# A change to a kernel

A Trainium2 kernel in raw Bass. Each change is traced through the code before it is run; then its result is given, and at the end why.

## The inputs

From the reference program:

~~~python
kernel_name = 'mk_xattn_ffn_d1_seqx_r2_c2380f'
_drawn_inputs = setup_inputs
def setup_inputs(seed: int=0):
    np.random.seed(seed)
    _w = jnp.asarray
    def _rec_inputs():
        import jax
        import jax.numpy as jnp
        _rk = jax.random.key(seed)
        x = -0.0003929 + 0.9999 * jax.random.normal(jax.random.fold_in(_rk, 1), (8, 512, 2048), jnp.float32)
        _lenS = 512 - jax.random.randint(jax.random.fold_in(_rk, 7), (8,), 0, max(1, 512 // 4) + 1, jnp.int32)
        _lenS2 = 512 - jax.random.randint(jax.random.fold_in(_rk, 8), (8,), 0, max(1, 512 // 4) + 1, jnp.int32)
        _ctx_4096P = jax.random.normal(jax.random.fold_in(_rk, 11), (8, 16, 2048), jnp.float32)
        _ctx_4096c = jax.random.dirichlet(jax.random.fold_in(_rk, 511), 0.3 * jnp.ones((16,), jnp.float32), (8, 512))
        _ctx_4096t = jnp.einsum('bsk,bkd->bsd', _ctx_4096c, _ctx_4096P)
        _ctx_4096t = _ctx_4096t * jax.lax.rsqrt(jnp.mean(jnp.square(_ctx_4096t)) + 1e-12) * 0.953939
        ctx_4096 = 2.81802e-05 + 1.00001 * (_ctx_4096t + 0.3 * jax.random.normal(jax.random.fold_in(_rk, 611), (8, 512, 2048), jnp.float32))
        return (x, ctx_4096)
    x, ctx_4096 = _rec_inputs()
    def _L0_xattn_setup():
        import jax, jax.numpy as jnp
        import numpy as np
        EMB_DIM = 256
        HEADS = 8
        key = jax.random.key(seed)
        kq, kk, kv = jax.random.split(key, 3)
        B, C, N = (8, EMB_DIM, 2048)
        q = jax.random.normal(kq, (B, C, N), dtype=jnp.float32)
        k = jax.random.normal(kk, (B, C, N), dtype=jnp.float32)
        v = jax.random.normal(kv, (B, C, N), dtype=jnp.float32)
        return {'q': q, 'k': k, 'v': v}
    _L0_xattn_all = _L0_xattn_setup()
    _L0_xattn_in = {k: v for k, v in _L0_xattn_all.items() if k in ()}
    del _L0_xattn_all
    def _L0_ffn_setup():
        import jax, jax.numpy as jnp
        import numpy as np
        LORA_SCALE = 16.0 / jnp.sqrt(16.0)
        TOP_K = 2
        key = jax.random.key(seed)
        k1, k2, k3, k4 = jax.random.split(key, 4)
        B_, S, D, O, E, R = (4, 1024, 2048, 2048, 4, 16)
        x = jax.random.normal(k1, (B_, S, D), dtype=jnp.float32)
        router_w = jax.random.normal(k2, (E, D), dtype=jnp.float32) * 0.02
        A = jax.random.normal(k3, (E, R, D), dtype=jnp.float32) * 0.02
        B = jax.random.normal(k4, (O,), dtype=jnp.float32)
        B = jax.random.normal(k4, (E, O, R), dtype=jnp.float32) * 0.02
        return {'x': x, 'router_w': router_w, 'A': A, 'B': B}
    _L0_ffn_all = _L0_ffn_setup()
    _L0_ffn_in = {k: v for k, v in _L0_ffn_all.items() if k in ('router_w', 'A', 'B')}
    del _L0_ffn_all
    return {'x': x, 'ctx_4096': ctx_4096, 'L0_ffn_router_w': _L0_ffn_in['router_w'], 'L0_ffn_A': _L0_ffn_in['A'], 'L0_ffn_B': _L0_ffn_in['B']}
def setup_inputs(seed=0):
    import zlib
    import numpy as np
    out = dict(_drawn_inputs(seed))
    spreads = {}
    factors = {}
    for name, (base, spread) in spreads.items():
        noise = np.random.default_rng([zlib.crc32(name.encode()), seed]).standard_normal(out[name].shape)
        drawn = base * np.exp(spread * noise) if base else spread * noise
        out[name] = jnp.asarray(drawn.astype(out[name].dtype))
    for name, factor in factors.items():
        out[name] = (out[name] * factor).astype(out[name].dtype)
    return out
~~~

## The kernel

This version passes the check below. Parts that the changes do not touch are left out, as marked.

~~~python
from contextlib import ExitStack
import concourse.bass as bass
from concourse import mybir
P = 128
ALU = mybir.AluOpType
ACT = mybir.ActivationFunctionType
AX = mybir.AxisListType
F32 = mybir.dt.float32
F32R = mybir.dt.float32r
BF16 = mybir.dt.bfloat16
EPS = 1e-5
LORA_SCALE = 4.0
G = 4
CH = 4
NCH = G * CH
DH = 64
E = 4
R = 16
ER = E * R
NQ = ER + E + 1
COL_SUM = ER + E
COL_SQ = 72
COL_BEATS = 74
COL_RANK = COL_BEATS + 2 * E * E
COL_GREC = COL_RANK + E
COL_GSCALE = COL_GREC + 2
COL_MID = COL_GSCALE + 2
VW = P + 2
C_IDENT = 0
C_ONES = P
C_ORDER = 2 * P
C_HALF = 2 * P + 2 * E * E
C_WIDTH = C_HALF + 2
def after(eng, sem, value):
    if value > 0:
        eng.wait_ge(sem, value)
def xattn_lora_moe_kernel(nc, x, xt, ctxt, wt, bt, consts, out):
    N = x.shape[-1]
    NT = x.shape[0] * x.shape[1] // P
    NP = NT // 2
    W = N // G
# ... lines 42 to 44 left out
    FIRST = -8
    LAST = 4 * (NT - 1) + 29
    with ExitStack() as stack:
        def sb(name, shape, dt=F32):
            return stack.enter_context(nc.sbuf_tensor(name, shape, dt))
        def bank(name, shape=(P, 512)):
            return stack.enter_context(nc.psum_tensor(name, list(shape), F32))
        def sem(name):
            return stack.enter_context(nc.semaphore(name))
        ctx_sb = sb("ctx_sb", [P, 4, NCH // 2, VW, 2])
        ek_sb = sb("ek_sb", [P, 2, NCH, P])
        x_sb = sb("x_sb", [P, 4, N])
        y_sb = sb("y_sb", [P, 8, NCH, P])
        attnT = sb("attnT", [P, 4, W])
        sq_a = sb("sq_a", [P, 2, H2])
        sq_b = sb("sq_b", [P, H2])
        sq_sum = sb("sq_sum", [P, 2, P])
        junk = sb("junk", [P, N], BF16)
        max_n = sb("max_n", [P, 2, P])
        kmax = sb("kmax", [P, 2])
        kmax_row = sb("kmax_row", [P, 2, P])
        kv_sb = sb("kv_sb", [P, 2, DH + 2])
        rden = sb("rden", [P, 2, CH])
        rz = sb("rz", [P, 2])
        x_sum = sb("x_sum", [P, 4])
        negmean1 = sb("negmean1", [P, 4])
        x_sq = sb("x_sq", [P, 4])
        var1e = sb("var1e", [P, 4])
        rstd1 = sb("rstd1", [P, 4])
        nbias1 = sb("nbias1", [P, 4])
        negmean2 = sb("negmean2", [P, 2])
        ex2 = sb("ex2", [P, 2])
# ... lines 77 to 94 left out
        ident = cst[:, C_IDENT:C_IDENT + P]
        ones = cst[:, C_ONES:C_ONES + P]
        order_mask = cst[:, C_ORDER:C_ORDER + 2 * E * E]
        minus_half = cst[:, C_HALF:C_HALF + 1]
        b_rows = sq_a[:].rearrange("p h n -> p (h n)")
        kv_ps = [bank("kv_ps0"), bank("kv_ps1")]
        raw_ps = [bank("raw_ps0", (P, 2, 256)), bank("raw_ps1", (P, 2, 256))]
        num_ps = bank("num_ps", (P, 2, 512))
        delta_ps = bank("delta_ps")
        turn_ps = bank("turn_ps")
        ctx_landed = [sem(f"ctx_landed{i}") for i in range(4)]
        x_landed = [sem(f"x_landed{i}") for i in range(4)]
        y_landed = [sem(f"y_landed{i}") for i in range(8)]
        out_stored = [sem(f"out_stored{i}") for i in range(8)]
        last_stored = sem("last_stored")
        cst_landed = sem("cst_landed")
        w_landed = sem("w_landed")
        b_landed = sem("b_landed")
        maxT_done = sem("maxT_done")
        kmaxT_done = sem("kmaxT_done")
        kv_done = sem("kv_done")
        num_done = sem("num_done")
        raw_done = sem("raw_done")
        sq_done = sem("sq_done")
        sq_halved = sem("sq_halved")
        sq_folded = sem("sq_folded")
        sq_summed = sem("sq_summed")
        midT_done = sem("midT_done")
        delta_done = sem("delta_done")
        w_summed = sem("w_summed")
        tables_loaded = sem("tables_loaded")
        row_made = sem("row_made")
        x_summed = sem("x_summed")
        x_squared = sem("x_squared")
        ek_made = sem("ek_made")
        q_made = sem("q_made")
        sq_made = sem("sq_made")
        kv_copied = sem("kv_copied")
        gexp_made = sem("gexp_made")
        hi_made = sem("hi_made")
        w_mean_made = sem("w_mean_made")
        b_hi_made = sem("b_hi_made")
        max_made = sem("max_made")
        kmax_made = sem("kmax_made")
        negmean1_made = sem("negmean1_made")
        var1e_made = sem("var1e_made")
        nbias1_made = sem("nbias1_made")
        rz_made = sem("rz_made")
        rden_made = sem("rden_made")
        attn_made = sem("attn_made")
        out_made = sem("out_made")
        b_lo_made = sem("b_lo_made")
        negmean2_made = sem("negmean2_made")
# ... lines 148 to 168 left out
        rstd2_made = sem("rstd2_made")
        def tile_at(q, offset):
            t, g = divmod(q - offset, 4)
            return (t, g) if 0 <= t < NT else (None, g)
        def pair_at(q, offset):
            p, r = divmod(q - 4 - offset, 8)
            return p if r == 0 and 0 <= p < NP else None
        def delta_at(q):
            p, i = divmod(q - 21, 8)
            return (p, i) if 0 <= p < NP else (None, i)
        def chunks(g):
            return slice(g * CH, (g + 1) * CH)
        def cols(g):
            return slice(g * W, (g + 1) * W)
        def pair_slots(p):
            return slice(2 * (p % 4), 2 * (p % 4) + 2)
        block = stack.enter_context(nc.Block())
        @block.sync
        def _(sp):
            PIECES = 2
            CP = NCH // 2 // PIECES
            XW = N // PIECES
            YC = NCH // PIECES
            def load_ctx(t, k):
                c = slice(k * CP, (k + 1) * CP)
                sp.dma_start(ctx_sb[:, t % 4, c, :, :].rearrange("p a c b -> p a (c b)"),
                             ctxt[t][:, c, :, :].rearrange("p a c b -> p a (c b)")).then_inc(ctx_landed[t % 4], 16)
            def load_x(t, k):
                c = slice(k * XW, (k + 1) * XW)
                sp.dma_start(x_sb[:, t % 4, c], x_rows[t * P:(t + 1) * P, c]).then_inc(x_landed[t % 4], 16)
            def load_y(t, k):
                c = slice(k * YC, (k + 1) * YC)
                sp.dma_start(y_sb[:, t % 8, c, :], xt[t][:, c, :]).then_inc(y_landed[t % 8], 16)
            def store(t, k):
                c = slice(k * YC, (k + 1) * YC)
                sp.dma_start(out[t, :, c, :].rearrange("p j c -> p (j c)"),
                             y_sb[:, t % 8, c, :].rearrange("p j c -> p (j c)")).then_inc(out_stored[t % 8], 16)
            def store_last(i):
                c = slice(2 * i, 2 * i + 2)
                sp.dma_start(out[NT - 2:NT, :, c, :].rearrange("t p j c -> p t (j c)"),
                             y_sb[:, pair_slots(NP - 1), c, :].rearrange("p t j c -> p t (j c)")
                             ).then_inc(last_stored, 16)
            def whole(load, t):
                for k in range(PIECES):
                    load(t, k)
            def quarters_done(q, offset):
                return min(q - offset + 1, 4 * NT)
            sp.dma_start(cst[:], consts).then_inc(cst_landed, 16)
            whole(load_ctx, 0)
            whole(load_x, 0)
            whole(load_ctx, 1)
            sp.dma_start(w_sb[:], wt).then_inc(w_landed, 16)
            whole(load_x, 1)
            whole(load_ctx, 2)
            whole(load_y, 0)
            sp.dma_start(b_rows, bt).then_inc(b_landed, 16)
            whole(load_y, 1)
            whole(load_x, 2)
            whole(load_ctx, 3)
            STEP = 4 // PIECES
            for q in range(0, 4 * NT + 28, STEP):
                last = q + STEP - 1
                p, r = divmod(q - 26, 8)
                if 0 <= p < NP - 1:
                    t, k = 2 * p + r // STEP % 2, r // (2 * STEP)
                    after(sp, raw_done, quarters_done(q - 1, 7))
                    sp.wait_ge(out_made, 8 * p + 8 // PIECES * (k + 1))
                    store(t, k)
                t, r = divmod(q + 10, 4)
                if 3 <= t < NT:
                    after(sp, num_done, 4 * (t - 4) + r + STEP)
                    load_x(t, r // STEP)
                t, r = divmod(q, 4)
                if 2 <= t < NT:
                    after(sp, raw_done, quarters_done(q, 7))
                    if t >= 8:
                        sp.wait_ge(out_stored[t % 8], 16 * PIECES * (t // 8))
                    load_y(t, r // STEP)
                t, r = divmod(q + 16, 4)
                if t < NT:
                    sp.wait_ge(kv_done, 4 * (t - 4) + r + STEP)
                    load_ctx(t, r // STEP)
            for i in range(8):
                sp.wait_ge(out_made, 8 * (NP - 1) + i + 1)
                store_last(i)
            for k in range(8):
                uses = len(range(k, NT - 2, 8))
                sp.wait_ge(out_stored[k], 16 * PIECES * uses)
            sp.wait_ge(last_stored, 16 * 8)
        @block.gpsimd
        def _(pool):
            def shift(t, g):
                if t is None:
                    return
                if g == 0:
                    pool.wait_ge(row_made, t + 1)
                after(pool, kv_done, 4 * (t - 2) + g + 1)
                pool.tensor_tensor(ek_sb[:, t % 2, chunks(g), :].rearrange("p (a b) c -> p a b c", b=2),
                                   ctx_sb[:, t % 4, 2 * g:2 * g + 2, 1:P + 1, :].rearrange("p a c b -> p a b c"),
                                   kmax_row[:, t % 2, :].unsqueeze(1).unsqueeze(1).to_broadcast([P, 2, 2, P]),
                                   ALU.subtract).then_inc(shifted, 1)
            def add_x(t, g):
                if t is None:
                    return
                if g == 0:
                    pool.wait_ge(y_landed[t % 8], 32 * (t // 8 + 1))
                pool.wait_ge(attn_made, 4 * t + g + 1)
                y = y_sb[:, t % 8, chunks(g), :].rearrange("p j c -> p (j c)")
                pool.tensor_tensor(y, attnT[:, g, :], y, ALU.add).then_inc(x1_made, 1)
            def root1(q):
                t, g = tile_at(q, 0)
                if t is None or g:
                    return
                i = t % 4
                pool.wait_ge(var1e_made, t + 1)
                pool.tensor_tensor(rstd1[:, i:i + 1], var1e[:, i:i + 1], minus_half, ALU.pow).then_inc(rstd1_made, 1)
            def root2(q):
                p = pair_at(q, 13)
                if p is None:
                    return
                pool.wait_ge(negmean2_made, p + 1)
                pool.tensor_tensor(mean_sq[:], negmean2[:], negmean2[:], ALU.mult).then_inc(mean_sq_made, 1)
                pool.wait_ge(ex2_made, p + 1)
                pool.wait_ge(mean_sq_made, p + 1)
                pool.tensor_tensor(var2e[:], ex2[:], mean_sq[:], ALU.subtract).then_inc(var2e_made, 1)
                pool.wait_ge(var2e_made, p + 1)
                pool.tensor_tensor(rstd2[:], var2e[:], minus_half.to_broadcast([P, 2]),
                                   ALU.pow).then_inc(rstd2_made, 1)
            pool.memset(kv_sb[:], 1.0).then_inc(kv_ones_made, 1)
            pool.wait_ge(cst_landed, 16)
            for q in range(FIRST, LAST + 1):
                root1(q)
# ... lines 301 to 304 left out
        def _(pe):
            def turn_max(q):
                t, g = tile_at(q, -4)
                if t is None or g:
                    return
                pe.wait_ge(max_made, 4 * t + 4)
                after(pe, row_made, t)
                pe.transpose(turn_ps[:, 0:P], max_n[:, t % 2, :], ident).then_inc(maxT_done, 1)
            def spread_kmax(q):
                t, g = tile_at(q, -3)
                if t is None or g:
                    return
                pe.wait_ge(kmax_made, t + 1)
                pe.transpose(turn_ps[:, P:2 * P], kmax[:, t % 2:t % 2 + 1].to_broadcast([P, P]),
                             ident).then_inc(kmaxT_done, 1)
            def kv(t, g):
                if t is None:
                    return
                if g == 0:
                    after(pe, kv_copied, t - 1)
                    after(pe, sq_summed, min(t - 2, NT))
                if g % 2 == 0:
                    pe.wait_ge(ek_made, 2 * t + g // 2 + 1)
                for j in range(g * CH, (g + 1) * CH):
                    for h in range(2):
                        d = slice(h * DH, (h + 1) * DH)
                        v = slice(h * (DH + 1), (h + 1) * (DH + 1))
                        mm = pe.matmul(kv_ps[t % 2][d, h:h + DH + 1], ek_sb[:, t % 2, j, d],
                                       ctx_sb[:, t % 4, j // 2, v, j % 2],
                                       start=(j == 0), stop=(j == NCH - 1), skip_group_check=True)
                mm.then_inc(kv_done, 1)
            def numerator(t, g):
                if t is None:
                    return
                if g == 0:
                    pe.wait_ge(kv_copied, t + 1)
                if g % 2 == 0:
                    pe.wait_ge(q_made, 2 * t + g // 2 + 1)
                after(pe, attn_made, 4 * t + g)
                for j in range(CH):
                    c = g * CH + j
                    for h in range(2):
                        d = slice(h * DH, (h + 1) * DH)
                        for half in range(2):
                            n = slice(half * DH, (half + 1) * DH)
                            mm = pe.matmul(num_ps[n, h, j * (DH + 1):(j + 1) * (DH + 1)],
                                           x_sb[d, t % 4, c * P + half * DH:c * P + (half + 1) * DH],
                                           kv_sb[d, t % 2, 0:DH + 1], start=True, stop=True, skip_group_check=True)
                mm.then_inc(num_done, 1)
            def project(t, g):
                if t is None:
                    return
                p, odd = divmod(t, 2)
                if g == 0:
                    after(pe, lo_made, p - 1)
                    if t == 0:
                        pe.wait_ge(w_centred, 1)
                pe.wait_ge(x1_made, 4 * t + g + 1)
                for j in range(g * CH, (g + 1) * CH):
                    for half in range(2):
                        c = slice(half * DH, (half + 1) * DH)
                        mm = pe.matmul(raw_ps[p % 2][c, odd, 0:NQ], y_sb[:, t % 8, j, c], w_sb[:, j, :],
                                       start=(odd == 0 and j == 0), stop=(j == NCH - 1), skip_group_check=True)
                mm.then_inc(raw_done, 1)
            def fold_squares(q):
                t, g = tile_at(q, 10)
                if t is None or g:
                    return
                pe.wait_ge(sq_halved, t + 1)
                after(pe, kv_copied, min(t + 2, NT))
                for k in range(2):
                    for s in range(4):
                        at = (4 * k + s) * P
                        mm = pe.matmul(kv_ps[(t + 1) % 2][32 * s:32 * s + 32, 2 * P:3 * P], ones[:, 0:32],
                                       sq_b[:, at:at + P], start=(k == 0), stop=(k == 1), skip_group_check=True)
                mm.then_inc(sq_folded, 1)
            def sum_squares(q):
                t, g = tile_at(q, 12)
                if t is None or g:
                    return
                p, odd = divmod(t, 2)
                pe.wait_ge(sq_summed, t + 1)
                pe.matmul(raw_ps[p % 2][:, odd, COL_SQ:COL_SQ + 2], sq_sum[:, t % 2, :], ones[:, 0:2],
                          start=False, stop=True, skip_group_check=True).then_inc(sq_done, 1)
            def turn_mid(q):
                p = pair_at(q, 15)
                if p is None:
                    return
                pe.wait_ge(mid_made, 2 * p + 2)
                for d in range(2):
                    pe.transpose(raw_ps[p % 2][:, d, COL_MID:COL_MID + P], mid[:, d, :], ident).then_inc(midT_done, 1)
            def delta(p, i):
                if p is None:
                    return
                if i == 0:
                    pe.wait_ge(lo_made, p + 1)
                    if p == 0:
                        pe.wait_ge(b_hi_made, 1)
                        pe.wait_ge(b_lo_made, 4)
                after(pe, out_made, 8 * p + i)
                for k in range(2):
                    j = 2 * i + k
                    to = delta_ps[:, k * 2 * P:(k + 1) * 2 * P]
                    pe.matmul(to, b_hi[:, j * P:(j + 1) * P], midT[:, p % 2, :], start=True, stop=False)
                    mm = pe.matmul(to, b_lo[:, j * P:(j + 1) * P], midT[:, p % 2, :], start=False, stop=True)
                mm.then_inc(delta_done, 1)
            def sum_w():
                pe.wait_ge(w_landed, 16)
                for j in range(NCH):
                    mm = pe.matmul(raw_ps[1][:, 0, 0:NQ], ones, w_sb[:, j, :], start=(j == 0), stop=(j == NCH - 1))
                mm.then_inc(w_summed, 1)
            pe.wait_ge(cst_landed, 16)
            for _ in range(40):
                pe.transpose(raw_ps[0][:, 0, 0:P], ident, ident)
            for q in range(FIRST, LAST + 1):
                delta(*delta_at(q))
                turn_max(q)
                spread_kmax(q)
                sum_squares(q)
                if q == 1:
                    sum_w()
                numerator(*tile_at(q, 5))
                kv(*tile_at(q, 0))
                project(*tile_at(q, 7))
                fold_squares(q)
                turn_mid(q)
        @block.scalar
        def _(act):
            def spread_row(t):
                if not 0 <= t < NT:
                    return
                act.wait_ge(kmaxT_done, t + 1)
                after(act, shifted, 4 * (t - 1))
                act.activation(kmax_row[:, t % 2, :], turn_ps[:, P:2 * P], ACT.Copy).then_inc(row_made, 1)
            def sum_x(t):
                if not 0 <= t < NT:
                    return
                act.wait_ge(x_landed[t % 4], 32 * (t // 4 + 1))
                after(act, x_squared, t)
                act.activation(junk[:], x_sb[:, t % 4, :], ACT.Copy,
                               accum_out=x_sum[:, t % 4:t % 4 + 1]).then_inc(x_summed, 1)
            def square_x(t):
                if not 0 <= t < NT:
                    return
                act.wait_ge(negmean1_made, t + 1)
                act.activation(junk[:], x_sb[:, t % 4, :], ACT.Square, bias=negmean1[:, t % 4:t % 4 + 1],
                               accum_out=x_sq[:, t % 4:t % 4 + 1]).then_inc(x_squared, 1)
            def keys(t, h):
                if not 0 <= t < NT:
                    return
                act.wait_ge(shifted, 4 * t + 2 * h + 2)
                k = ek_sb[:, t % 2, 8 * h:8 * h + 8, :].rearrange("p j c -> p (j c)")
                act.activation(k, k, ACT.Exp).then_inc(ek_made, 1)
            def queries(t, h):
                if not 0 <= t < NT:
                    return
                act.wait_ge(nbias1_made, t + 1)
                half = x_sb[:, t % 4, h * H2:(h + 1) * H2]
                act.activation(half, half, ACT.Exp, bias=nbias1[:, t % 4:t % 4 + 1],
                               scale=rstd1[:, t % 4:t % 4 + 1]).then_inc(q_made, 1)
            def square_x1(t, h):
                if not 0 <= t < NT:
                    return
                act.wait_ge(x1_made, 4 * t + 2 * h + 2)
                after(act, sq_folded, t if h else t - 1)
                if t == 0 and h == 0:
                    act.wait_ge(b_lo_made, 4)
                to = sq_b[:] if h else sq_a[:, t % 2, :]
                act.activation(to, y_sb[:, t % 8, 8 * h:8 * h + 8, :].rearrange("p j c -> p (j c)"),
                               ACT.Square).then_inc(sq_made, 1)
            def copy_kv(t):
                if not 0 <= t < NT:
                    return
                act.wait_ge(rz_made, 2 * t + 2)
                after(act, num_done, 4 * (t - 1))
                if t == 0:
                    act.wait_ge(kv_ones_made, 1)
                act.activation(kv_sb[:, t % 2, 0:DH], kv_ps[t % 2][:, 1:DH + 1], ACT.Copy,
                               scale=rz[:, t % 2:t % 2 + 1]).then_inc(kv_copied, 1)
            def copy_squares(t):
                if not 0 <= t < NT:
                    return
                act.wait_ge(sq_folded, t + 1)
                after(act, sq_done, t - 1)
                act.activation(sq_sum[:, t % 2, :], kv_ps[(t + 1) % 2][:, 2 * P:3 * P], ACT.Copy,
                               scale=1.0 / 32.0).then_inc(sq_summed, 1)
            def gate_exp(q):
                p = pair_at(q, 14)
                if p is None:
                    return
                act.wait_ge(rstd2_made, p + 1)
                act.wait_ge(below_made, p + 1)
                for d in range(2):
                    act.activation(gexp[:, d, :], below_max[:, d, :], ACT.Exp,
                                   scale=rstd2[:, d:d + 1]).then_inc(gexp_made, 1)
            def mid_high(q):
                p = pair_at(q, 16)
                if p is None:
                    return
                act.wait_ge(midT_done, 2 * p + 2)
                after(act, delta_done, 8 * (p - 1))
                act.activation(midT[:, p % 2, :].rearrange("p (d c) -> p d c", d=2),
                               raw_ps[p % 2][:, :, COL_MID:COL_MID + P], ACT.Copy).then_inc(hi_made, 1)
            act.wait_ge(cst_landed, 16)
            act.activation(junk[:, 0:P], ident, ACT.Exp).then_inc(tables_loaded, 1)
            act.wait_ge(tables_loaded, 1)
            for q in range(FIRST, LAST + 1):
                T, r = divmod(q, 4)
                if r == 0:
                    mid_high(q)
                    square_x1(T - 2, 0)
                    copy_kv(T - 1)
                    sum_x(T + 1)
                if r == 1:
                    spread_row(T + 1)
                    keys(T, 1)
                    square_x1(T - 2, 1)
                    queries(T - 1, 1)
                if r == 2:
                    gate_exp(q)
                    square_x(T + 1)
                if r == 3:
# ... lines 527 to 533 left out
                if q == 0:
                    act.wait_ge(b_landed, 16)
                    act.activation(b_hi[:], b_rows, ACT.Copy).then_inc(b_hi_made, 1)
        @block.vector
        def _(dve):
            def max_part(t, g):
                if t is None:
                    return
                if g == 0:
                    dve.wait_ge(ctx_landed[t % 4], 32 * (t // 4 + 1))
                    after(dve, maxT_done, t - 1)
                c = slice(g * 32, (g + 1) * 32)
                dve.tensor_reduce(max_n[:, t % 2, c], ctx_sb[:, t % 4, :, 1 + g * 32:33 + g * 32, :].rearrange("p a c b -> p c a b"), AX.XY,
                                  ALU.max).then_inc(max_made, 1)
            def max_whole(q):
                t, g = tile_at(q, -4)
                if t is None or g:
                    return
                dve.wait_ge(maxT_done, t + 1)
                after(dve, kmaxT_done, t - 1)
                dve.tensor_reduce(kmax[:, t % 2:t % 2 + 1], turn_ps[:, 0:P], AX.X, ALU.max).then_inc(kmax_made, 1)
            def ln1_mean(q):
                t, g = tile_at(q, -3)
                if t is None or g:
                    return
                dve.wait_ge(x_summed, t + 1)
                dve.tensor_scalar(negmean1[:, t % 4:t % 4 + 1], x_sum[:, t % 4:t % 4 + 1], -1.0 / N, None,
                                  ALU.mult).then_inc(negmean1_made, 1)
            def ln1_var(q):
                t, g = tile_at(q, -1)
                if t is None or g:
                    return
                dve.wait_ge(x_squared, t + 1)
                dve.tensor_scalar(var1e[:, t % 4:t % 4 + 1], x_sq[:, t % 4:t % 4 + 1], 1.0 / N, EPS, ALU.mult,
                                  ALU.add).then_inc(var1e_made, 1)
            def ln1_bias(q):
                t, g = tile_at(q, 1)
                if t is None or g:
                    return
                i = t % 4
                dve.wait_ge(rstd1_made, t + 1)
                dve.tensor_scalar(nbias1[:, i:i + 1], negmean1[:, i:i + 1], rstd1[:, i:i + 1], None,
                                  ALU.mult).then_inc(nbias1_made, 1)
            def halve_squares(q):
                t, g = tile_at(q, 10)
                if t is None or g:
                    return
                dve.wait_ge(sq_made, 2 * t + 2)
                dve.tensor_tensor(sq_b[:], sq_b[:], sq_a[:, t % 2, :], ALU.add).then_inc(sq_halved, 1)
            def kv_recip(q):
                t, g = tile_at(q, 4)
                if t is None or g:
                    return
                dve.wait_ge(kv_done, 4 * t + 4)
                after(dve, kv_copied, t - 1)
                for h in range(2):
                    d = slice(h * DH, (h + 1) * DH)
                    den = h * (DH + 1)
                    dve.reciprocal(rz[d, t % 2:t % 2 + 1], kv_ps[t % 2][d, den:den + 1]).then_inc(rz_made, 1)
            heads = num_ps[:, :, 0:4 * (DH + 1)].rearrange("p b (k w) -> p b k w", w=DH + 1)
            def normalise(t, g):
                if t is None:
                    return
                dve.wait_ge(num_done, 4 * t + g + 1)
                dve.reciprocal(rden[:], heads[:, :, :, DH]).then_inc(rden_made, 1)
                dve.wait_ge(rden_made, 4 * t + g + 1)
                after(dve, x1_made, 4 * (t - 1) + g + 1)
                dve.tensor_tensor(attnT[:, g, :].rearrange("p (k b d) -> p b k d", b=2, d=DH),
                                  heads[:, :, :, 0:DH], rden[:].unsqueeze(3).to_broadcast([P, 2, CH, DH]),
                                  ALU.mult).then_inc(attn_made, 1)
            def add_delta(p, i):
                if p is None:
                    return
                dve.wait_ge(delta_done, 8 * p + i + 1)
                y = y_sb[:, pair_slots(p), 2 * i:2 * i + 2, :]
                dve.tensor_tensor(y, delta_ps[:].rearrange("p (j t c) -> p t j c", j=2, t=2), y,
                                  ALU.add).then_inc(out_made, 1)
            def gate_centre(p):
                raw = raw_ps[p % 2]
                dve.wait_ge(raw_done, 8 * p + 8)
                dve.wait_ge(sq_done, 2 * p + 2)
                dve.tensor_scalar(negmean2[:], raw[:, :, COL_SUM], -1.0 / N, None, ALU.mult).then_inc(negmean2_made, 1)
                dve.tensor_scalar(ex2[:], raw[:, :, COL_SQ], 1.0 / N, EPS, ALU.mult, ALU.add).then_inc(ex2_made, 1)
            def gate_logits(p):
                lg = raw_ps[p % 2][:, :, ER:ER + E]
                dve.wait_ge(raw_done, 8 * p + 8)
                dve.tensor_copy(logits[:], lg).then_inc(logits_made, 1)
                dve.tensor_reduce(lmax[:], lg, AX.X, ALU.max).then_inc(lmax_made, 1)
            def gate_below(p):
                dve.wait_ge(lmax_made, p + 1)
                dve.tensor_tensor(below_max[:], raw_ps[p % 2][:, :, ER:ER + E],
                                  lmax[:].unsqueeze(2).to_broadcast([P, 2, E]), ALU.subtract).then_inc(below_made, 1)
            def centre_weights():
                dve.wait_ge(w_mean_made, 1)
                w = w_sb[:, :, 0:ER + E]
                dve.tensor_tensor(w, w, w_mean[:].unsqueeze(1).to_broadcast([P, NCH, ER + E]),
                                  ALU.subtract).then_inc(w_centred, 1)
            def beats(p):
                return raw_ps[p % 2][:, :, COL_BEATS:COL_BEATS + 2 * E * E].rearrange("p t (i j) -> p t i j", i=E)
            def gate_beats(p, part):
                dve.wait_ge(logits_made, p + 1)
                them = raw_ps[p % 2][:, :, ER:ER + E].unsqueeze(2).to_broadcast([P, 2, E, E])
                it = logits[:].unsqueeze(3).to_broadcast([P, 2, E, E])
                dve.tensor_tensor(beats(p)[:, :, :, part * E:(part + 1) * E], them, it,
                                  ALU.is_ge if part else ALU.is_gt).then_inc(beats_made, 1)
            def gate_mask(p):
                dve.wait_ge(beats_made, 2 * p + 2)
                dve.tensor_tensor(beats_m[:].rearrange("p t i j -> p t (i j)"),
                                  raw_ps[p % 2][:, :, COL_BEATS:COL_BEATS + 2 * E * E],
                                  order_mask.unsqueeze(1).to_broadcast([P, 2, 2 * E * E]),
                                  ALU.mult).then_inc(beats_masked, 1)
            def rank(p):
                return raw_ps[p % 2][:, :, COL_RANK:COL_RANK + E]
            def gate_rank(p):
                dve.wait_ge(beats_masked, p + 1)
                dve.tensor_reduce(rank(p), beats_m[:], AX.X, ALU.add).then_inc(rank_made, 1)
            def gate_select(p):
                dve.wait_ge(rank_made, p + 1)
                dve.wait_ge(gexp_made, 2 * p + 2)
                dve.scalar_tensor_tensor(out=gsel[:], in0=rank(p), scalar=2.0, in1=gexp[:], op0=ALU.is_lt,
                                         op1=ALU.mult).then_inc(gsel_made, 1)
            def gate_sum(p):
                dve.wait_ge(gsel_made, p + 1)
                dve.tensor_reduce(gsum[:], gsel[:], AX.X, ALU.add).then_inc(gsum_made, 1)
            def gate_scale(p):
                grec = raw_ps[p % 2][:, :, COL_GREC]
                gscale = raw_ps[p % 2][:, :, COL_GSCALE]
                dve.wait_ge(gsum_made, p + 1)
                dve.reciprocal(grec, gsum[:]).then_inc(grec_made, 1)
                dve.wait_ge(grec_made, p + 1)
                dve.scalar_tensor_tensor(out=gscale, in0=grec, scalar=LORA_SCALE, in1=rstd2[:], op0=ALU.mult,
                                         op1=ALU.mult).then_inc(gscale_made, 1)
                dve.wait_ge(gscale_made, p + 1)
                dve.tensor_tensor(gates[:], gscale.unsqueeze(2).to_broadcast([P, 2, E]), gsel[:],
                                  ALU.mult).then_inc(gates_made, 1)
            def gate_mid(p):
                dve.wait_ge(gates_made, p + 1)
                after(dve, midT_done, 2 * p)
                for d in range(2):
                    dve.tensor_tensor(
                        mid[:, d, :].rearrange("p (k e r) -> p k e r", k=2, e=E),
                        raw_ps[p % 2][:, d, 0:ER].rearrange("p (e r) -> p e r", e=E).unsqueeze(1)
                        .to_broadcast([P, 2, E, R]),
                        gates[:, d, :].unsqueeze(1).unsqueeze(3).to_broadcast([P, 2, E, R]),
                        ALU.mult).then_inc(mid_made, 1)
            def mid_low(q):
                p = pair_at(q, 16)
                if p is None:
                    return
                dve.wait_ge(hi_made, p + 1)
                rows = slice(ER, 2 * ER)
                low = midT[rows, p % 2, :].rearrange("p (d c) -> p d c", d=2)
                dve.tensor_tensor(low, raw_ps[p % 2][rows, :, COL_MID:COL_MID + P], low.bitcast(F32),
                                  ALU.subtract).then_inc(lo_made, 1)
            for q in range(FIRST, LAST + 1):
# ... lines 689 to 691 left out
                a, b, c = pair_at(q, 13), pair_at(q, 14), pair_at(q, 15)
                if b is not None:
                    gate_beats(b, 0)
                if c is not None:
                    gate_mid(c)
                max_part(*tile_at(q, -8))
                halve_squares(q)
                kv_recip(q)
                if a is not None:
                    gate_centre(a)
                if b is not None:
                    gate_beats(b, 1)
                    gate_mask(b)
                if not early:
                    max_whole(q)
                mid_low(q)
                add_delta(*delta_at(q))
                if a is not None:
                    gate_logits(a)
                if b is not None:
                    gate_rank(b)
                normalise(*tile_at(q, 5))
                if a is not None:
                    gate_below(a)
                if b is not None:
                    gate_select(b)
                    gate_sum(b)
                    gate_scale(b)
# ... lines 720 to 729 left out
_INS = ["x", "ctx_4096", "L0_ffn_router_w", "L0_ffn_A", "L0_ffn_B"]
# ... lines 731 to 734 left out
    def turned(a):
        return np.asarray(a).reshape(nt, P, NCH, P).transpose(0, 3, 2, 1)
# ... lines 737 to 753 left out
def kernel(**inputs):
# ... lines 755 to 761 left out
    for name, a in laid.items():
        a = np.ascontiguousarray(a)
        arrays[f"in_{name}_dram"] = a
        args.append(nc.dram_tensor(f"in_{name}_dram", a.shape, _mybir.dt.from_np(a.dtype), kind="ExternalInput").ap())
    shape = laid["xt"].shape
    args.append(nc.dram_tensor("out_0_dram", shape, _mybir.dt.float32, kind="ExternalOutput").ap())
# ... lines 768 to 772 left out
~~~

## The check

Each version is built for the chip and then run in the instruction-level simulator with its race detector on. The run must end, and the outputs must be finite and agree with the reference within bounds. A version can fail by a data race, a semaphore race, a deadlock, NaN or inf, wrong values, a read of memory that it has not written, or a refusal by the build. The simulator fills memory that was never written with NaN and refuses most reads of bytes that still belong to an earlier tile.

## Change 1, to the kernel above

~~~diff
--- before.py
+++ after.py
@@ -66,6 +66,8 @@
         kv_sb = sb("kv_sb", [P, 2, DH + 2])
         rden = sb("rden", [P, 2, CH])
         rz = sb("rz", [P, 2])
+        bn_parts = sb("bn_parts", [P, 4, G, 6])
+        bn_out = sb("bn_out", [P, 4, 2])
         x_sum = sb("x_sum", [P, 4])
         negmean1 = sb("negmean1", [P, 4])
         x_sq = sb("x_sq", [P, 4])
@@ -100,8 +102,9 @@
         kv_ps = [bank("kv_ps0"), bank("kv_ps1")]
         raw_ps = [bank("raw_ps0", (P, 2, 256)), bank("raw_ps1", (P, 2, 256))]
         num_ps = bank("num_ps", (P, 2, 512))
-        delta_ps = bank("delta_ps")
-        turn_ps = bank("turn_ps")
+        delta_ps = [bank("delta_ps0"), bank("delta_ps1")]
+        MAX_T = slice(P, 2 * P)
+        KMAX_T = slice(3 * P, 4 * P)
         ctx_landed = [sem(f"ctx_landed{i}") for i in range(4)]
         x_landed = [sem(f"x_landed{i}") for i in range(4)]
         y_landed = [sem(f"y_landed{i}") for i in range(8)]
@@ -116,7 +119,6 @@
         num_done = sem("num_done")
         raw_done = sem("raw_done")
         sq_done = sem("sq_done")
-        sq_halved = sem("sq_halved")
         sq_folded = sem("sq_folded")
         sq_summed = sem("sq_summed")
         midT_done = sem("midT_done")
@@ -136,6 +138,8 @@
         b_hi_made = sem("b_hi_made")
         max_made = sem("max_made")
         kmax_made = sem("kmax_made")
+        bn_parts_made = sem("bn_parts_made")
+        bn_made = sem("bn_made")
         negmean1_made = sem("negmean1_made")
         var1e_made = sem("var1e_made")
         nbias1_made = sem("nbias1_made")
@@ -226,28 +230,37 @@
             whole(load_x, 2)
             whole(load_ctx, 3)
             STEP = 4 // PIECES
+            ctx_piece = x_piece = xt_piece = out_piece = (cst_landed, 16)
             for q in range(0, 4 * NT + 28, STEP):
                 last = q + STEP - 1
-                p, r = divmod(q - 26, 8)
+                p, r = divmod(q - 24, 8)
                 if 0 <= p < NP - 1:
                     t, k = 2 * p + r // STEP % 2, r // (2 * STEP)
                     after(sp, raw_done, quarters_done(q - 1, 7))
                     sp.wait_ge(out_made, 8 * p + 8 // PIECES * (k + 1))
+                    after(sp, *xt_piece)
                     store(t, k)
+                    out_piece = (out_stored[t % 8], 32 * (t // 8) + 16 * (k + 1))
                 t, r = divmod(q + 10, 4)
                 if 3 <= t < NT:
                     after(sp, num_done, 4 * (t - 4) + r + STEP)
+                    after(sp, *ctx_piece)
                     load_x(t, r // STEP)
+                    x_piece = (x_landed[t % 4], 32 * (t // 4) + 16 * (r // STEP + 1))
                 t, r = divmod(q, 4)
                 if 2 <= t < NT:
                     after(sp, raw_done, quarters_done(q, 7))
                     if t >= 8:
                         sp.wait_ge(out_stored[t % 8], 16 * PIECES * (t // 8))
+                    after(sp, *out_piece)
                     load_y(t, r // STEP)
+                    xt_piece = (y_landed[t % 8], 32 * (t // 8) + 16 * (r // STEP + 1))
                 t, r = divmod(q + 16, 4)
                 if t < NT:
                     sp.wait_ge(kv_done, 4 * (t - 4) + r + STEP)
+                    after(sp, *x_piece)
                     load_ctx(t, r // STEP)
+                    ctx_piece = (ctx_landed[t % 4], 32 * (t // 4) + 16 * (r // STEP + 1))
             for i in range(8):
                 sp.wait_ge(out_made, 8 * (NP - 1) + i + 1)
                 store_last(i)
@@ -309,13 +322,13 @@
                     return
                 pe.wait_ge(max_made, 4 * t + 4)
                 after(pe, row_made, t)
-                pe.transpose(turn_ps[:, 0:P], max_n[:, t % 2, :], ident).then_inc(maxT_done, 1)
+                pe.transpose(kv_ps[t % 2][:, MAX_T], max_n[:, t % 2, :], ident).then_inc(maxT_done, 1)
             def spread_kmax(q):
                 t, g = tile_at(q, -3)
                 if t is None or g:
                     return
                 pe.wait_ge(kmax_made, t + 1)
-                pe.transpose(turn_ps[:, P:2 * P], kmax[:, t % 2:t % 2 + 1].to_broadcast([P, P]),
+                pe.transpose(kv_ps[t % 2][:, KMAX_T], kmax[:, t % 2:t % 2 + 1].to_broadcast([P, P]),
                              ident).then_inc(kmaxT_done, 1)
             def kv(t, g):
                 if t is None:
@@ -370,13 +383,14 @@
                 t, g = tile_at(q, 10)
                 if t is None or g:
                     return
-                pe.wait_ge(sq_halved, t + 1)
+                pe.wait_ge(sq_made, 2 * t + 2)
                 after(pe, kv_copied, min(t + 2, NT))
-                for k in range(2):
+                for k in range(NCH // 4):
                     for s in range(4):
-                        at = (4 * k + s) * P
+                        sq = sq_b if k >= 2 else sq_a[:, t % 2, :]
+                        at = (4 * k + s) % 8 * P
                         mm = pe.matmul(kv_ps[(t + 1) % 2][32 * s:32 * s + 32, 2 * P:3 * P], ones[:, 0:32],
-                                       sq_b[:, at:at + P], start=(k == 0), stop=(k == 1), skip_group_check=True)
+                                       sq[:, at:at + P], start=(k == 0), stop=(k == 3), skip_group_check=True)
                 mm.then_inc(sq_folded, 1)
             def sum_squares(q):
                 t, g = tile_at(q, 12)
@@ -401,10 +415,10 @@
                     if p == 0:
                         pe.wait_ge(b_hi_made, 1)
                         pe.wait_ge(b_lo_made, 4)
-                after(pe, out_made, 8 * p + i)
+                after(pe, out_made, 8 * p + i - 1)
                 for k in range(2):
                     j = 2 * i + k
-                    to = delta_ps[:, k * 2 * P:(k + 1) * 2 * P]
+                    to = delta_ps[i % 2][:, k * 2 * P:(k + 1) * 2 * P]
                     pe.matmul(to, b_hi[:, j * P:(j + 1) * P], midT[:, p % 2, :], start=True, stop=False)
                     mm = pe.matmul(to, b_lo[:, j * P:(j + 1) * P], midT[:, p % 2, :], start=False, stop=True)
                 mm.then_inc(delta_done, 1)
@@ -435,18 +449,18 @@
                     return
                 act.wait_ge(kmaxT_done, t + 1)
                 after(act, shifted, 4 * (t - 1))
-                act.activation(kmax_row[:, t % 2, :], turn_ps[:, P:2 * P], ACT.Copy).then_inc(row_made, 1)
+                act.activation(kmax_row[:, t % 2, :], kv_ps[t % 2][:, KMAX_T], ACT.Copy).then_inc(row_made, 1)
             def sum_x(t):
-                if not 0 <= t < NT:
+                if not 0 <= t < NT or t % 2 == 0:
                     return
                 act.wait_ge(x_landed[t % 4], 32 * (t // 4 + 1))
-                after(act, x_squared, t)
+                after(act, x_squared, t // 2)
                 act.activation(junk[:], x_sb[:, t % 4, :], ACT.Copy,
                                accum_out=x_sum[:, t % 4:t % 4 + 1]).then_inc(x_summed, 1)
             def square_x(t):
-                if not 0 <= t < NT:
-                    return
-                act.wait_ge(negmean1_made, t + 1)
+                if not 0 <= t < NT or t % 2 == 0:
+                    return
+                act.wait_ge(negmean1_made, t // 2 + 1)
                 act.activation(junk[:], x_sb[:, t % 4, :], ACT.Square, bias=negmean1[:, t % 4:t % 4 + 1],
                                accum_out=x_sq[:, t % 4:t % 4 + 1]).then_inc(x_squared, 1)
             def keys(t, h):
@@ -551,35 +565,46 @@
                     return
                 dve.wait_ge(maxT_done, t + 1)
                 after(dve, kmaxT_done, t - 1)
-                dve.tensor_reduce(kmax[:, t % 2:t % 2 + 1], turn_ps[:, 0:P], AX.X, ALU.max).then_inc(kmax_made, 1)
+                dve.tensor_reduce(kmax[:, t % 2:t % 2 + 1], kv_ps[t % 2][:, MAX_T], AX.X, ALU.max).then_inc(kmax_made, 1)
+            def bn_part(t, g):
+                if t is None or t % 2:
+                    return
+                if g == 0:
+                    dve.wait_ge(x_landed[t % 4], 32 * (t // 4 + 1))
+                dve.bn_stats(bn_parts[:, t % 4, g, :], x_sb[:, t % 4, cols(g)]).then_inc(bn_parts_made, 1)
             def ln1_mean(q):
                 t, g = tile_at(q, -3)
-                if t is None or g:
-                    return
-                dve.wait_ge(x_summed, t + 1)
+                if t is None or g or t % 2 == 0:
+                    return
+                dve.wait_ge(x_summed, t // 2 + 1)
                 dve.tensor_scalar(negmean1[:, t % 4:t % 4 + 1], x_sum[:, t % 4:t % 4 + 1], -1.0 / N, None,
                                   ALU.mult).then_inc(negmean1_made, 1)
             def ln1_var(q):
                 t, g = tile_at(q, -1)
                 if t is None or g:
                     return
-                dve.wait_ge(x_squared, t + 1)
-                dve.tensor_scalar(var1e[:, t % 4:t % 4 + 1], x_sq[:, t % 4:t % 4 + 1], 1.0 / N, EPS, ALU.mult,
-                                  ALU.add).then_inc(var1e_made, 1)
+                i = t % 4
+                if t % 2:
+                    dve.wait_ge(x_squared, t // 2 + 1)
+                    dve.tensor_scalar(var1e[:, i:i + 1], x_sq[:, i:i + 1], 1.0 / N, EPS, ALU.mult,
+                                      ALU.add).then_inc(var1e_made, 1)
+                else:
+                    dve.wait_ge(bn_parts_made, 2 * t + 4)
+                    dve.bn_aggr(bn_out[:, i, :], bn_parts[:, i, :, :].rearrange("p g s -> p (g s)")).then_inc(bn_made, 1)
+                    dve.wait_ge(bn_made, t // 2 + 1)
+                    dve.tensor_scalar(var1e[:, i:i + 1], bn_out[:, i, 1:2], EPS, None, ALU.add).then_inc(var1e_made, 1)
             def ln1_bias(q):
                 t, g = tile_at(q, 1)
                 if t is None or g:
                     return
                 i = t % 4
                 dve.wait_ge(rstd1_made, t + 1)
-                dve.tensor_scalar(nbias1[:, i:i + 1], negmean1[:, i:i + 1], rstd1[:, i:i + 1], None,
-                                  ALU.mult).then_inc(nbias1_made, 1)
-            def halve_squares(q):
-                t, g = tile_at(q, 10)
-                if t is None or g:
-                    return
-                dve.wait_ge(sq_made, 2 * t + 2)
-                dve.tensor_tensor(sq_b[:], sq_b[:], sq_a[:, t % 2, :], ALU.add).then_inc(sq_halved, 1)
+                if t % 2:
+                    dve.tensor_scalar(nbias1[:, i:i + 1], negmean1[:, i:i + 1], rstd1[:, i:i + 1], None,
+                                      ALU.mult).then_inc(nbias1_made, 1)
+                else:
+                    dve.tensor_scalar(nbias1[:, i:i + 1], bn_out[:, i, 0:1], rstd1[:, i:i + 1], -1.0, ALU.mult,
+                                      ALU.mult).then_inc(nbias1_made, 1)
             def kv_recip(q):
                 t, g = tile_at(q, 4)
                 if t is None or g:
@@ -606,7 +631,7 @@
                     return
                 dve.wait_ge(delta_done, 8 * p + i + 1)
                 y = y_sb[:, pair_slots(p), 2 * i:2 * i + 2, :]
-                dve.tensor_tensor(y, delta_ps[:].rearrange("p (j t c) -> p t j c", j=2, t=2), y,
+                dve.tensor_tensor(y, delta_ps[i % 2][:].rearrange("p (j t c) -> p t j c", j=2, t=2), y,
                                   ALU.add).then_inc(out_made, 1)
             def gate_centre(p):
                 raw = raw_ps[p % 2]
@@ -695,7 +720,6 @@
                 if c is not None:
                     gate_mid(c)
                 max_part(*tile_at(q, -8))
-                halve_squares(q)
                 kv_recip(q)
                 if a is not None:
                     gate_centre(a)
@@ -705,6 +729,7 @@
                 if not early:
                     max_whole(q)
                 mid_low(q)
+                bn_part(*tile_at(q, -5))
                 add_delta(*delta_at(q))
                 if a is not None:
                     gate_logits(a)
~~~

### Trace

1. Hunks in order.
 - SBUF gains `bn_parts` [P,4,4,6] and `bn_out` [P,4,2].
 - `turn_ps` goes; `delta_ps` becomes two banks. `MAX_T` is columns 128:256 and `KMAX_T` is 384:512, both used inside `kv_ps[t % 2]`.
 - `sq_halved` goes; `bn_parts_made` and `bn_made` arrive.
 - The sync loop stores two quarters earlier and waits on the latest piece of another stream.
 - `turn_max`, `spread_kmax`, `spread_row` and `max_whole` move to `kv_ps[t % 2]`.
 - `fold_squares` reads `sq_a` and `sq_b` directly, with four k steps.
 - `delta` and `add_delta` alternate banks, and `delta` waits for one less.
 - `sum_x`, `square_x` and `ln1_mean` keep odd tiles only. Even tiles use `bn_part`, with branches in `ln1_var` and `ln1_bias`.
 - `halve_squares` is removed, and `bn_part(*tile_at(q, -5))` is added.

2. Space. `bn_parts` adds 384 bytes and `bn_out` 32 bytes per partition, a small growth. PSUM holds kv 2, raw 2, num 2 and delta 2, which is 8 banks of 8. It fits.

3. Do the piece waits in sync hang, or can other increments meet them? At q=0, `load_ctx(4,0)` sets `ctx_piece` to (ctx_landed[0], 48). At q=2, `load_x(3,0)` waits for that before `load_ctx(4,1)` is issued, so only piece 0 can supply it. `x_piece` is then (x_landed[3], 16), and it is awaited before `load_x(3,1)`. A store awaits `xt_piece` before the next `load_y`. `out_piece` is awaited by the `load_y` of the same trip, before piece k=1 of that tile. All targets are met by their own pieces.

4. Does the earlier store hang? At sync q=24+8p, k=0 needs `out_made` 8p+4. `delta_at` puts i=3 at q=24+8p. The same trip then issues `load_x(8+2p,1)`, first needed by `bn_part` at q=4(8+2p)-5 = 27+8p. k=1 at q=28+8p needs 8p+8, made at vector q=28+8p. Its load of x tile 9+2p is needed at q=32+8p, and ctx tile 11+2p at q=36+8p. No cycle. Slot reuse: `load_y(8)` at q=32 needs `out_stored[0]` 32, and the stores of tile 0 are at q=24 and q=28. Good.

5. Batch statistics. For even t, four parts per tile give 4(t/2+1) = 2t+4, matching `dve.wait_ge(bn_parts_made, 2 * t + 4)`: t=0 gives 4, t=2 gives 8. Parts run at q=4t-5..4t-2, before `ln1_var` at 4t-1. `bn_made` is t/2+1. Mean is column 0 and variance column 1, so `nbias1` is -mean·rstd. `var1e` is the variance plus EPS, the same scale as x_sq/N. `var1e_made` still rises once per tile. Each chunk is 512 wide, for which the Trainium skill gives no rule.

6. Can `queries` overwrite x before `bn_part` has read it? `queries` waits for `nbias1_made`, which follows `rstd1_made`, `var1e_made`, `bn_made` and all parts. Odd tiles: t=1 wants `x_summed` 1 and `negmean1_made` 1; t=3 wants `x_squared` 1 before rewriting `junk`, then 2. The counts agree.

7. Squares. k=0,1 take 1024 columns of `sq_a` and k=2,3 take `sq_b`: 16 blocks into four quadrants, with start at k=0 and stop at k=3. The old sum gave the same value. The removed block carried the wait `sq_made` 2t+2, which now sits in `fold_squares`. Rewriting `sq_a` slot t%2 needs `sq_folded` t-1 (tile t-2 folded) and `sq_b` needs t. Both hold.

8. Delta banks. Before i, bank i%2 was last read by addition 8p+i-2, which is count 8p+i-1. For i=0 that is 8p-1, i=6 of the previous pair. Exact.

9. Shared `kv_ps`: bytes and bits. kv uses columns 0:66, max 128:256, folded squares 256:384 and kmax 384:512. They are disjoint. `turn_max(t)` at q=4t-4 and `spread_kmax(t)` at 4t-3 lie between kv(t-2), ending at 4t-5, and kv(t), starting at 4t, so no open accumulation loses its bits. Values survive.

10. Folded squares against the new users of the bank. `fold_squares(t-3)` at q=4t-2 writes the bank that `spread_row(t)` reads at scalar q=4t-3. The fold waits for `sq_made` 2(t-3)+2, produced by `square_x1(t-3,1)`, later in the same scalar trip than `spread_row`; the scalar queue is strict FIFO. For the older fold, t-5, `sum_squares(t-5)` on the tensor engine waited for its `sq_summed` at q=4t-8, before `turn_max(t)`. Covered.

11. Is the bank free of readers of kv(t-2) when `turn_max(t)` writes? Take t=2, bank 0. Tensor q=3 ends with kv(0,3); q=4 reaches `turn_max(2)`, which waits for `max_made` 12 and `row_made` 2. `max_made` 12 comes from `max_part(2,3)` at vector q=3. `row_made` 2 comes from `spread_row(1)` at scalar q=1. The readers of kv(0) are `kv_recip(0)` at vector q=4 and `copy_kv(0)` at scalar q=4, both after those increments. The tensor engine first waits for `kv_copied` 1 in `numerator(0,0)` at q=5, after both `turn_max(2)` and `spread_kmax(2)`. So the transpose into bank 0 and the read of bank 0 have no order.

12. Middle trip, t=10. `turn_max(10)` at q=36 waits for `max_made` 44 and `row_made` 10. The latest `kv_copied` wait before it is `fold_squares(6)` at q=34, value 8. The readers of kv(8) need `kv_copied` 9. Still unordered.

13. A second pair in that bank: `max_whole(t)` on the vector engine reads `MAX_T` after waiting only for `maxT_done` and `kmaxT_done`. `copy_kv(t-2)` on the scalar engine reads columns 1:65 after `rz_made`. In vector q=4t-4, `kv_recip(t-2)` releases the copy, and the non-early `max_whole` follows within the same trip. The `early` lines are left out, yet neither function's body waits for `kv_copied` t-1. Overlap in time is likely.

14. Does disjointness of columns excuse this? The Trainium skill's PSUM page says that two engines on the same bank and quadrant at once raise a collision even at disjoint columns, reads against reads included, and tells authors to guard by bank. All four quadrants are shared here. The old `turn_ps` was a bank of its own, so its `row_made` wait was enough; in `kv_ps` it is not.

15. Weighing. Counts, values, space and DMA order close. The missing order between `turn_max(t)`, `spread_kmax(t)` or `max_whole(t)` and the readers of kv(t-2) recurs from t=2 on. The expected failure is a PSUM bank conflict. The doubt is whether the detector reports disjoint columns that do not meet in simulated time.

Verdict before the run: it fails with a data race (chance of passing: 30 in 100).

### Result

The version failed with a data race.

~~~text
PsumBankConflict: PSUM bank conflict (core 0): DVE READ(kv_ps0) and the earlier PE WRITE(kv_ps0) both use PSUM bank 0, partitions 0-31, and nothing orders them: the earlier instruction is PE instruction #93 and engine DVE is only synchronized with PE instructions through #92.
Prior Instruction I-1759 :  PE Matmult wait:S[row_made]>=2 out=[dt.float32@kv_ps0_set+128:[[512, 128], [1, 128]]] in=[dt.float32@cst_set:[[290, 128], [1, 128]], dt.float32@max_n_set:[[256, 128], [1, 128]]] start_tensor_calc=True stop_tensor_calc=True is_transpose=True tile_size=(128, 128) tile_position=(0, 0)  update:S[maxT_done]++1
Current Instruction I-8791 : DVE Reciprocal wait:S[kv_done]>=4 out=[dt.float32@rz_set:[[2, 64], [1, 1]]] in=[dt.float32@kv_ps0_set:[[512, 64], [1, 1]]]  update:S[rz_made]++1
~~~

## Trying a fix

Steps 11 and 15 found it. PE #93 is `turn_max(2)`; DVE, synchronised through #92, runs `kv_recip(0)`. `turn_max(t)` must await `kv_copied` t-1. The likely early `max_whole` must then follow `kv_recip`, so the recip moves into it.

~~~diff
--- before.py
+++ after.py
@@ -322,4 +322,5 @@
                     return
                 pe.wait_ge(max_made, 4 * t + 4)
+                after(pe, kv_copied, t - 1)
                 after(pe, row_made, t)
                 pe.transpose(kv_ps[t % 2][:, MAX_T], max_n[:, t % 2, :], ident).then_inc(maxT_done, 1)
@@ -561,4 +562,5 @@
                                   ALU.max).then_inc(max_made, 1)
             def max_whole(q):
+                kv_recip(q)
                 t, g = tile_at(q, -4)
                 if t is None or g:
@@ -721,5 +723,4 @@
                     gate_mid(c)
                 max_part(*tile_at(q, -8))
-                kv_recip(q)
                 if a is not None:
                     gate_centre(a)
~~~

`kv_copied` t-1 follows both readers of kv(t-2), and `maxT_done` carries that order to `max_whole(t)`; `spread_kmax(t)` follows in queue order. `kv_recip(t-2)` needs only `kv_done` 4t-4, from tensor trip 4t-5, so no printed wait closes a cycle. The move assumes that the left-out early branch calls `max_whole(q)`, once per trip in all. A second fault in the statistics or DMA order remains possible, but traces clean. Chance of passing: 82 in 100.

The patched version passed the check.

The pass bears out the missing order between `turn_max` and the readers of kv(t-2); the patched version was not run on a chip. The patch cures it, keeping the shared bank and giving up the transpose's overlap with the copy. Moving `kv_recip` rests on a guess at left-out lines, and no run tested that hunk alone. "`kv_recip(t-2)` needs only `kv_done` 4t-4" is false: `after(dve, kv_copied, t - 1)` there also asks for t-3.

## Why change 1 failed

The rule, which the message applies and the Trainium skill's PSUM page states, is that two engines may not use one bank and quadrant at once, whatever the columns. Before the change, a bank held only the two transposes, so `after(pe, row_made, t)` was enough.

A chip is exposed too (not run): an overlap raises `PSUM_COLLISION`, and colliding reads mostly return wrong data.

The trace in hindsight. Step 11 decided it, and step 14 supplied the bank rule.

Step 3 is false in "`out_piece` is awaited by the `load_y` of the same trip". With NT = 32, `load_y` ends before q=128, while the stores of p=13 and p=14 run at q=128 to 142 with no such wait. "A store awaits `xt_piece` before the next `load_y`" is false for the first trips: `load_y` runs from q=8, while the first store is at q=24, so no `xt_piece` wait stands between the pieces loaded at q=8 to 22.

Step 13's second pair, `max_whole(t)` against `copy_kv(t-2)`, is ordered in the patched version through `maxT_done`, since the transpose now follows the copy. The result settles part of step 15's doubt: the detector reports disjoint columns of one bank.

To carry over. When scratch data moves from its own PSUM bank into free columns of a shared bank, check that each new access is ordered with every other engine's access to that bank and quadrant, whatever the columns. A wait that protected the old bank's readers need not cover the new bank's.
